# DLRM tower in raw Bass: producer semaphores given an initial credit with waits re-based, id reload ordered through the transposes, and one output store at the end

A Trainium2 kernel in raw Bass, reviewed for correctness before it was run.

## The reference

~~~python
import numpy as np
import jax
import jax.numpy as jnp
def _softmax(x, axis=-1):
    return jax.nn.softmax(x, axis=axis)
def _gelu(x):
    return jax.nn.gelu(x, approximate=True)
def _silu(x):
    return jax.nn.silu(x)
def _sigmoid(x):
    return jax.nn.sigmoid(x)
def _layernorm(x, axis=-1, eps=1e-05):
    m = jnp.mean(x, axis=axis, keepdims=True)
    v = jnp.var(x, axis=axis, keepdims=True)
    return (x - m) / jnp.sqrt(v + eps)
def _scatter_add(tgt, idx, src, axis=0):
    return tgt.at[idx].add(src)
def _segment_sum(src, seg, n):
    return jax.ops.segment_sum(src, seg, n)
kernel_name = 'mk_dlrm_tower_d1_rec_r8_63a06d'
def setup_inputs(seed: int=0):
    np.random.seed(seed)
    _w = jnp.asarray
    def _rec_inputs():
        import jax
        import jax.numpy as jnp
        _tk = jax.random.key(seed)
        ids = jnp.stack([jax.random.randint(jax.random.fold_in(_tk, 200 + f), (2048,), 0, v, jnp.int32) for f, v in enumerate([1250, 1250, 1250, 1000, 1250, 1000, 125000, 1250, 1250, 1250, 12500, 12500, 12500, 1250, 12500, 1250, 12500, 1000, 12500, 1000, 1000, 12500, 12500, 1250, 1000, 1000])], axis=1)
        tbl_0 = 0.05 * jax.random.normal(jax.random.fold_in(_tk, 500 + 0), (1250, 128), jnp.float32)
        tbl_1 = 0.05 * jax.random.normal(jax.random.fold_in(_tk, 500 + 1), (1250, 128), jnp.float32)
        tbl_2 = 0.05 * jax.random.normal(jax.random.fold_in(_tk, 500 + 2), (1250, 128), jnp.float32)
        tbl_3 = 0.05 * jax.random.normal(jax.random.fold_in(_tk, 500 + 3), (1000, 128), jnp.float32)
        tbl_4 = 0.05 * jax.random.normal(jax.random.fold_in(_tk, 500 + 4), (1250, 128), jnp.float32)
        tbl_5 = 0.05 * jax.random.normal(jax.random.fold_in(_tk, 500 + 5), (1000, 128), jnp.float32)
        tbl_6 = 0.05 * jax.random.normal(jax.random.fold_in(_tk, 500 + 6), (125000, 128), jnp.float32)
        tbl_7 = 0.05 * jax.random.normal(jax.random.fold_in(_tk, 500 + 7), (1250, 128), jnp.float32)
        tbl_8 = 0.05 * jax.random.normal(jax.random.fold_in(_tk, 500 + 8), (1250, 128), jnp.float32)
        tbl_9 = 0.05 * jax.random.normal(jax.random.fold_in(_tk, 500 + 9), (1250, 128), jnp.float32)
        tbl_10 = 0.05 * jax.random.normal(jax.random.fold_in(_tk, 500 + 10), (12500, 128), jnp.float32)
        tbl_11 = 0.05 * jax.random.normal(jax.random.fold_in(_tk, 500 + 11), (12500, 128), jnp.float32)
        tbl_12 = 0.05 * jax.random.normal(jax.random.fold_in(_tk, 500 + 12), (12500, 128), jnp.float32)
        tbl_13 = 0.05 * jax.random.normal(jax.random.fold_in(_tk, 500 + 13), (1250, 128), jnp.float32)
        tbl_14 = 0.05 * jax.random.normal(jax.random.fold_in(_tk, 500 + 14), (12500, 128), jnp.float32)
        tbl_15 = 0.05 * jax.random.normal(jax.random.fold_in(_tk, 500 + 15), (1250, 128), jnp.float32)
        tbl_16 = 0.05 * jax.random.normal(jax.random.fold_in(_tk, 500 + 16), (12500, 128), jnp.float32)
        tbl_17 = 0.05 * jax.random.normal(jax.random.fold_in(_tk, 500 + 17), (1000, 128), jnp.float32)
        tbl_18 = 0.05 * jax.random.normal(jax.random.fold_in(_tk, 500 + 18), (12500, 128), jnp.float32)
        tbl_19 = 0.05 * jax.random.normal(jax.random.fold_in(_tk, 500 + 19), (1000, 128), jnp.float32)
        tbl_20 = 0.05 * jax.random.normal(jax.random.fold_in(_tk, 500 + 20), (1000, 128), jnp.float32)
        tbl_21 = 0.05 * jax.random.normal(jax.random.fold_in(_tk, 500 + 21), (12500, 128), jnp.float32)
        tbl_22 = 0.05 * jax.random.normal(jax.random.fold_in(_tk, 500 + 22), (12500, 128), jnp.float32)
        tbl_23 = 0.05 * jax.random.normal(jax.random.fold_in(_tk, 500 + 23), (1250, 128), jnp.float32)
        tbl_24 = 0.05 * jax.random.normal(jax.random.fold_in(_tk, 500 + 24), (1000, 128), jnp.float32)
        tbl_25 = 0.05 * jax.random.normal(jax.random.fold_in(_tk, 500 + 25), (1000, 128), jnp.float32)
        _rk = jax.random.fold_in(_tk, 7)
        r_dense_x = -0.000514642 + 1.00011 * jax.random.normal(jax.random.fold_in(_rk, 101), (2048, 128), jnp.float32)
        W_top1 = 0.0456912 * jax.random.normal(jax.random.fold_in(_tk, 801), (479, 512), jnp.float32)
        W_top2 = 0.0441942 * jax.random.normal(jax.random.fold_in(_tk, 802), (512, 256), jnp.float32)
        W_top3 = 0.0625 * jax.random.normal(jax.random.fold_in(_tk, 803), (256, 1), jnp.float32)
        b_top1 = jnp.zeros((512,), jnp.float32)
        b_top2 = jnp.zeros((256,), jnp.float32)
        return (r_dense_x, ids, tbl_0, tbl_1, tbl_2, tbl_3, tbl_4, tbl_5, tbl_6, tbl_7, tbl_8, tbl_9, tbl_10, tbl_11, tbl_12, tbl_13, tbl_14, tbl_15, tbl_16, tbl_17, tbl_18, tbl_19, tbl_20, tbl_21, tbl_22, tbl_23, tbl_24, tbl_25, W_top1, b_top1, W_top2, b_top2, W_top3)
    r_dense_x, ids, tbl_0, tbl_1, tbl_2, tbl_3, tbl_4, tbl_5, tbl_6, tbl_7, tbl_8, tbl_9, tbl_10, tbl_11, tbl_12, tbl_13, tbl_14, tbl_15, tbl_16, tbl_17, tbl_18, tbl_19, tbl_20, tbl_21, tbl_22, tbl_23, tbl_24, tbl_25, W_top1, b_top1, W_top2, b_top2, W_top3 = _rec_inputs()
    def _L0_rec_setup():
        import jax, jax.numpy as jnp
        import numpy as np
        F = 26
        D = 128
        B = 2048
        _TRIU_I, _TRIU_J = np.triu_indices(F + 1, k=1)
        _TRIU_I = jnp.asarray(_TRIU_I)
        _TRIU_J = jnp.asarray(_TRIU_J)
        key = jax.random.key(seed)
        k1, k2 = jax.random.split(key)
        sparse_x = jax.random.normal(k1, (B, F, D), dtype=jnp.float32)
        dense_x = jax.random.normal(k2, (B, D), dtype=jnp.float32)
        return {'sparse_x': sparse_x, 'dense_x': dense_x}
    _L0_rec_all = _L0_rec_setup()
    _L0_rec_in = {k: v for k, v in _L0_rec_all.items() if k in ()}
    del _L0_rec_all
    return {'r_dense_x': r_dense_x, 'ids': ids, 'tbl_0': tbl_0, 'tbl_1': tbl_1, 'tbl_2': tbl_2, 'tbl_3': tbl_3, 'tbl_4': tbl_4, 'tbl_5': tbl_5, 'tbl_6': tbl_6, 'tbl_7': tbl_7, 'tbl_8': tbl_8, 'tbl_9': tbl_9, 'tbl_10': tbl_10, 'tbl_11': tbl_11, 'tbl_12': tbl_12, 'tbl_13': tbl_13, 'tbl_14': tbl_14, 'tbl_15': tbl_15, 'tbl_16': tbl_16, 'tbl_17': tbl_17, 'tbl_18': tbl_18, 'tbl_19': tbl_19, 'tbl_20': tbl_20, 'tbl_21': tbl_21, 'tbl_22': tbl_22, 'tbl_23': tbl_23, 'tbl_24': tbl_24, 'tbl_25': tbl_25, 'W_top1': W_top1, 'b_top1': b_top1, 'W_top2': W_top2, 'b_top2': b_top2, 'W_top3': W_top3}
def reference(r_dense_x, ids, tbl_0, tbl_1, tbl_2, tbl_3, tbl_4, tbl_5, tbl_6, tbl_7, tbl_8, tbl_9, tbl_10, tbl_11, tbl_12, tbl_13, tbl_14, tbl_15, tbl_16, tbl_17, tbl_18, tbl_19, tbl_20, tbl_21, tbl_22, tbl_23, tbl_24, tbl_25, W_top1, b_top1, W_top2, b_top2, W_top3):
    import jax
    import jax.numpy as jnp
    def _L0_rec_ref(sparse_x, dense_x):
        import jax, jax.numpy as jnp
        import numpy as np
        F = 26
        D = 128
        B = 2048
        _TRIU_I, _TRIU_J = np.triu_indices(F + 1, k=1)
        _TRIU_I = jnp.asarray(_TRIU_I)
        _TRIU_J = jnp.asarray(_TRIU_J)
        combined = jnp.concatenate([sparse_x, dense_x[:, None, :]], axis=1)
        interact = jnp.einsum('bfd,bgd->bfg', combined, combined)
        return interact[:, _TRIU_I, _TRIU_J]
    e = jnp.stack([tbl_0[ids[:, 0]], tbl_1[ids[:, 1]], tbl_2[ids[:, 2]], tbl_3[ids[:, 3]], tbl_4[ids[:, 4]], tbl_5[ids[:, 5]], tbl_6[ids[:, 6]], tbl_7[ids[:, 7]], tbl_8[ids[:, 8]], tbl_9[ids[:, 9]], tbl_10[ids[:, 10]], tbl_11[ids[:, 11]], tbl_12[ids[:, 12]], tbl_13[ids[:, 13]], tbl_14[ids[:, 14]], tbl_15[ids[:, 15]], tbl_16[ids[:, 16]], tbl_17[ids[:, 17]], tbl_18[ids[:, 18]], tbl_19[ids[:, 19]], tbl_20[ids[:, 20]], tbl_21[ids[:, 21]], tbl_22[ids[:, 22]], tbl_23[ids[:, 23]], tbl_24[ids[:, 24]], tbl_25[ids[:, 25]]], axis=1)
    z = _L0_rec_ref(e, r_dense_x)
    z = z.reshape(z.shape[0], -1)
    h = jnp.concatenate([z, r_dense_x], axis=1)
    h = jnp.maximum(h @ W_top1 + b_top1, 0.0)
    h = jnp.maximum(h @ W_top2 + b_top2, 0.0)
    y = h @ W_top3
    return y
_drawn_inputs = setup_inputs
def setup_inputs(seed=0):
    import zlib
    import numpy as np
    out = dict(_drawn_inputs(seed))
    spreads = {'b_top1': (0.0, 0.1), 'b_top2': (0.0, 0.1)}
    factors = {}
    for name, (base, spread) in spreads.items():
        noise = np.random.default_rng([zlib.crc32(name.encode()), seed]).standard_normal(out[name].shape)
        drawn = base * np.exp(spread * noise) if base else spread * noise
        out[name] = jnp.asarray(drawn.astype(out[name].dtype))
    for name, factor in factors.items():
        out[name] = (out[name] * factor).astype(out[name].dtype)
    return out
~~~

## The kernel before

This version passed the check below.

~~~python
from contextlib import ExitStack
import concourse.bass as bass
from concourse import mybir
from concourse.alu_op_type import AluOpType as ALU
F32 = mybir.dt.float32
I32 = mybir.dt.int32
ACT = mybir.ActivationFunctionType
P = 128
TILES = 4
SLOTS = 32
QUAD = 4
BANK = 512
def build(nc, dense_t, ids, tables, w1, b1, w2, b2, w3, out):
    nf = len(tables)
    feats = nf + 1
    batch = dense_t.shape[1]
    n_super = TILES * P
    supers = batch // n_super
    groups = P // QUAD
    groups_super = n_super // QUAD
    assert groups_super == P and batch % n_super == 0
    pairs = feats * (feats - 1) // 2
    kz = 117
    n_kz = pairs // kz
    assert kz * n_kz == pairs
    d1, d2 = w1.shape[1], w2.shape[1]
    m1, m2 = d1 // P, d2 // P
    turn_groups = [list(range(f, min(f + 4, nf))) for f in range(0, nf, 4)]
    n_turn = len(turn_groups)
    assert (n_turn * TILES) % 2 == 0
    per_bank = BANK // (QUAD * feats)
    per_fill = 2 * per_bank
    n_gram = groups // per_fill
    assert n_gram * per_fill == groups and n_gram % 2 == 0
    pair_start = [q * feats - q * (q + 1) // 2 for q in range(feats)]
    col_groups = [list(range(q, min(q + 4, feats - 1))) for q in range(0, feats - 1, 4)]
    n_cols = len(col_groups)
    tail = ([("cols", g) for g in range(n_cols)] + [("zt", k) for k in range(n_kz)]
            + [("h1", m) for m in range(m1)] + [("h2", m) for m in range(m2)] + [("y", 0)])
    tail_bank = {key: j % 2 for j, key in enumerate(tail)}
    tail_nth = {key: j // 2 for j, key in enumerate(tail)}
    tail_per = [len([j for j in range(len(tail)) if j % 2 == b]) for b in range(2)]
    with ExitStack() as ctx:
        def sb(name, shape, dt=F32):
            return ctx.enter_context(nc.sbuf_tensor(name, shape, dt))
        def psum(name, shape):
            return ctx.enter_context(nc.psum_tensor(name, shape, F32))
        def sem(name):
            return ctx.enter_context(nc.semaphore(name))
        ident = sb("ident", [P, P])
        ids_sb = [sb(f"ids_sb{k}", [P, nf], I32) for k in range(TILES)]
        raw = [sb(f"raw{k}", [P, nf, P]) for k in range(TILES)]
        xt = [sb(f"xt{k}", [P, P, SLOTS]) for k in range(TILES)]
        dense_sb = sb("dense_sb", [P, batch])
        gram = sb("gram", [P, groups_super, feats])
        z = sb("z", [P, QUAD, pairs])
        zt = sb("zt", [P, n_kz, n_super])
        h1 = sb("h1", [P, m1, n_super])
        h2 = sb("h2", [P, m2, n_super])
        y = sb("y", [1, n_super])
        w1z_sb = sb("w1z_sb", [P, n_kz, d1])
        w1d_sb = sb("w1d_sb", [P, d1])
        w2_sb = sb("w2_sb", [P, m1, d2])
        w3_sb = sb("w3_sb", [P, m2])
        b1_sb = sb("b1_sb", [P, m1])
        b2_sb = sb("b2_sb", [P, m2])
        turn_ps = [psum(f"turn_ps{b}", [P, BANK]) for b in range(2)]
        gram_ps = [psum(f"gram_ps{b}", [P, 2, BANK]) for b in range(2)]
        tail_ps = [psum(f"tail_ps{b}", [P, BANK]) for b in range(2)]
        ident_ready = sem("ident_ready")
        dense_in = sem("dense_in")
        slots_opened = sem("slots_opened")
        ids_opened = sem("ids_opened")
        ids_in = [sem(f"ids_in{k}") for k in range(TILES)]
        rows_in = [[sem(f"rows_in{k}_{g}") for g in range(n_turn)] for k in range(TILES)]
        weights_in = sem("weights_in")
        ident_zero = sem("ident_zero")
        pad_ready = sem("pad_ready")
        turn_full = [sem(f"turn_full{k}") for k in range(TILES)]
        turn_copied = [sem(f"turn_copied{b}") for b in range(2)]
        dense_copied = sem("dense_copied")
        gram_full = sem("gram_full")
        gram_act = [sem(f"gram_act{b}") for b in range(2)]
        gram_dve = [sem(f"gram_dve{b}") for b in range(2)]
        tail_full = {kind: sem(f"{kind}_full") for kind in ("cols", "zt", "h1", "h2", "y")}
        tail_copied = [sem(f"tail_copied{b}") for b in range(2)]
        y_stored = sem("y_stored")
        block = ctx.enter_context(nc.Block())
        def turn_copy(eng, copy, T, k, g):
            n = n_turn * k + g
            fs = turn_groups[g]
            eng.wait_ge(turn_full[k], T * n_turn + (g + 1))
            src = turn_ps[n % 2][:, 0:len(fs) * P].rearrange("p (f b) -> p b f", b=P)
            copy(xt[k][:, :, fs[0]:fs[-1] + 1], src).then_inc(turn_copied[n % 2], 1)
        def gram_copy(eng, copy, done, quads, T, k, n):
            m = n_gram * k + n
            eng.wait_ge(gram_full, T * (n_gram * TILES) + (m + 1))
            if m == 0:
                eng.wait_ge(tail_full["cols"], T * n_cols)
            g0 = groups * k + per_fill * n
            for s in quads:
                rows = slice(32 * s, 32 * s + 32)
                src = gram_ps[m % 2][rows, :, 0:per_bank * QUAD * feats].rearrange(
                    "p b (g c) -> p b g c", g=per_bank)[:, :, :, s * feats:(s + 1) * feats]
                dst = gram[rows, g0:g0 + per_fill, :].rearrange("p (b g) c -> p b g c", b=2)
                last = copy(dst, src)
            last.then_inc(done[m % 2], 1)
        def tail_wait(eng, key, T):
            kind, j = key
            eng.wait_ge(tail_full[kind], T * len([1 for other in tail if other[0] == kind]) + (j + 1))
        def tail_copies(eng, copy, bias_relu, bank, T):
            for key in tail:
                if tail_bank[key] != bank:
                    continue
                kind, j = key
                tail_wait(eng, key, T)
                ps = tail_ps[bank]
                if kind == "cols":
                    for c, q in enumerate(col_groups[j]):
                        n = feats - 1 - q
                        src = ps[:, c * P:(c + 1) * P].rearrange("g (s p) -> g s p", s=QUAD)[:, :, q + 1:feats]
                        last = copy(z[:, :, pair_start[q]:pair_start[q] + n], src)
                elif kind == "zt":
                    src = ps[0:kz, :].rearrange("p (s g) -> p g s", s=QUAD)
                    last = copy(zt[0:kz, j, :].rearrange("p (g s) -> p g s", s=QUAD), src)
                elif kind == "h1":
                    last = bias_relu(h1[:, j, :], ps[:, :], b1_sb[:, j:j + 1])
                elif kind == "h2":
                    last = bias_relu(h2[:, j, :], ps[:, :], b2_sb[:, j:j + 1])
                else:
                    eng.wait_ge(y_stored, 16 * T)
                    last = copy(y[:, :], ps[0:1, :])
                last.then_inc(tail_copied[bank], 1)
        @block.sync
        def _(sp):
            def load_ids(k, T):
                for g in range(n_turn):
                    sp.wait_ge(rows_in[k][g], T * (16 * len(turn_groups[g])))
                    sp.sem_inc(ids_opened, 1)
                sp.dma_start(ids_sb[k][:, :], ids[:, bass.ds(T * TILES + k, 1), :].rearrange(
                    "p o f -> p (o f)")).then_inc(ids_in[k], 16)
            for k in range(TILES):
                sp.dma_start(ids_sb[k][:, :], ids[:, k, :]).then_inc(ids_in[k], 16)
            sp.dma_start(dense_sb[:, :], dense_t).then_inc(dense_in, 16)
            sp.dma_start(w1z_sb[0:kz, :, :], w1[0:pairs, :].rearrange("(k p) n -> p k n", p=kz)).then_inc(weights_in, 16)
            sp.dma_start(w1d_sb[:, :], w1[pairs:pairs + P, :]).then_inc(weights_in, 16)
            sp.dma_start(w2_sb[:, :, :], w2.rearrange("(k p) n -> p k n", p=P)).then_inc(weights_in, 16)
            sp.dma_start(w3_sb[:, :], w3).then_inc(weights_in, 16)
            sp.dma_start(b1_sb[:, :], b1).then_inc(weights_in, 16)
            sp.dma_start(b2_sb[:, :], b2).then_inc(weights_in, 16)
            with sp.Fori(1, supers) as T:
                for k in range(TILES):
                    load_ids(k, T)
        @block.gpsimd
        def _(pool):
            nc.gpsimd.memset(ident[:, :], 0.0).then_inc(ident_zero, 1)
            pool.wait_ge(ident_zero, 1)
            nc.gpsimd.affine_select(out=ident[:, :], in_=ident[:, :], compare_op=ALU.not_equal, fill=1.0, base=0,
                                    pattern=[[-1, P]], channel_multiplier=1).then_inc(ident_ready, 1)
            with pool.Fori(0, supers) as T:
                for k in range(TILES):
                    pool.wait_ge(ids_in[k], (T + 1) * 16)
                    pool.wait_ge(turn_full[k], T * n_turn)
                    pool.sem_inc(slots_opened, 1)
                    for g, fs in enumerate(turn_groups):
                        for f in fs:
                            nc.gpsimd.indirect_dma_start(
                                out=raw[k][:, f, :], out_offset=None, in_=tables[f],
                                in_offset=bass.IndirectOffsetOnAxis(ap=ids_sb[k][:, f:f + 1], axis=0),
                            ).then_inc(rows_in[k][g], 16)
        @block.tensor
        def _(pe):
            def turn_rows(T, k, g):
                n = n_turn * k + g
                pe.wait_ge(rows_in[k][g], (T + 1) * (16 * len(turn_groups[g])))
                pe.wait_ge(turn_copied[n % 2], T * (n_turn * TILES // 2) + n // 2)
                for c, f in enumerate(turn_groups[g]):
                    last = nc.tensor.transpose(turn_ps[n % 2][:, c * P:(c + 1) * P], raw[k][:, f, :], ident[:, :])
                last.then_inc(turn_full[k], 1)
            def products(T, k, n):
                m = n_gram * k + n
                for done in (gram_act, gram_dve):
                    pe.wait_ge(done[m % 2], T * (n_gram * TILES // 2) + m // 2)
                for g in range(per_fill):
                    b = (per_fill * n + g) * QUAD
                    col = (g % per_bank) * QUAD * feats
                    last = nc.tensor.matmul(gram_ps[m % 2][:, g // per_bank, col:col + QUAD * feats],
                                            xt[k][:, b:b + QUAD, :].rearrange("p b f -> p (b f)"),
                                            xt[k][:, b:b + QUAD, 0:feats], start=True, stop=True)
                last.then_inc(gram_full, 1)
            def tail_free(key, T):
                b = tail_bank[key]
                pe.wait_ge(tail_copied[b], T * tail_per[b] + tail_nth[key])
            def tail_has(kind, T):
                for b in range(2):
                    nth = [tail_nth[key] for key in tail if key[0] == kind and tail_bank[key] == b]
                    if nth:
                        pe.wait_ge(tail_copied[b], T * tail_per[b] + (max(nth) + 1))
            def mlp(T):
                for key in tail:
                    kind, j = key
                    ps = tail_ps[tail_bank[key]]
                    if j == 0:
                        if kind == "cols":
                            for b in range(2):
                                for done in (gram_act, gram_dve):
                                    pe.wait_ge(done[b], (T + 1) * (n_gram * TILES // 2))
                        elif kind == "zt":
                            tail_has("cols", T)
                        elif kind == "h1":
                            tail_has("zt", T)
                            pe.wait_ge(weights_in, 6 * 16)
                            pe.wait_ge(dense_in, 16)
                        elif kind == "h2":
                            tail_has("h1", T)
                        else:
                            tail_has("h2", T)
                    tail_free(key, T)
                    if kind == "cols":
                        for c, q in enumerate(col_groups[j]):
                            last = nc.tensor.transpose(ps[:, c * P:(c + 1) * P], gram[:, :, q], ident[:, :])
                    elif kind == "zt":
                        for s in range(QUAD):
                            last = nc.tensor.transpose(ps[0:kz, s * P:(s + 1) * P], z[:, s, j * kz:(j + 1) * kz],
                                                       ident[:, :])
                    elif kind == "h1":
                        w = slice(j * P, (j + 1) * P)
                        nc.tensor.matmul(ps[:, :], w1d_sb[:, w], dense_sb[:, bass.ds(T * n_super, n_super)],
                                         start=True, stop=False)
                        for c in range(n_kz):
                            last = nc.tensor.matmul(ps[:, :], w1z_sb[0:kz, c, w], zt[0:kz, c, :],
                                                    start=False, stop=(c == n_kz - 1))
                    elif kind == "h2":
                        for c in range(m1):
                            last = nc.tensor.matmul(ps[:, :], w2_sb[:, c, j * P:(j + 1) * P], h1[:, c, :],
                                                    start=(c == 0), stop=(c == m1 - 1))
                    else:
                        for c in range(m2):
                            last = nc.tensor.matmul(ps[0:1, :], w3_sb[:, c:c + 1], h2[:, c, :],
                                                    start=(c == 0), stop=(c == m2 - 1))
                    last.then_inc(tail_full[kind], 1)
            pe.wait_ge(ident_ready, 1)
            with pe.Fori(0, supers) as T:
                for k in range(TILES):
                    for g in range(n_turn):
                        turn_rows(T, k, g)
                    done = n_turn * (k + 1)
                    pe.wait_ge(turn_copied[0], T * (n_turn * TILES // 2) + (done + 1) // 2)
                    pe.wait_ge(turn_copied[1], T * (n_turn * TILES // 2) + done // 2)
                    pe.wait_ge(dense_copied, T * TILES + (k + 1))
                    pe.wait_ge(pad_ready, 1)
                    for n in range(n_gram):
                        products(T, k, n)
                mlp(T)
        def copies(eng, copy, T, k, bank):
            for g in range(n_turn):
                if (n_turn * k + g) % 2 == bank:
                    turn_copy(eng, copy, T, k, g)
        @block.scalar
        def _(act):
            copy = nc.scalar.copy
            act.wait_ge(dense_in, 16)
            act.wait_ge(weights_in, 6 * 16)
            with act.Fori(0, supers) as T:
                for k in range(TILES):
                    copies(act, copy, T, k, 0)
                    copy(xt[k][:, :, nf], dense_sb[:, bass.ds(T * n_super + k * P, P)]).then_inc(dense_copied, 1)
                    for n in range(n_gram):
                        gram_copy(act, copy, gram_act, (0, 1), T, k, n)
                tail_copies(act, copy, lambda o, i, b: nc.scalar.activation(o, i, ACT.Relu, bias=b), 0, T)
                act.wait_ge(tail_copied[0], (T + 1) * tail_per[0])
                act.dma_start(out[:, bass.ds(T * n_super, n_super)], y[:, :]).then_inc(y_stored, 16)
            act.wait_ge(y_stored, supers * 16)
        @block.vector
        def _(dve):
            copy = nc.vector.tensor_copy
            for k in range(TILES):
                last = nc.vector.memset(xt[k][:, :, feats:], 0.0)
            last.then_inc(pad_ready, 1)
            dve.wait_ge(weights_in, 6 * 16)
            with dve.Fori(0, supers) as T:
                for k in range(TILES):
                    copies(dve, copy, T, k, 1)
                    for n in range(n_gram):
                        gram_copy(dve, copy, gram_dve, (2, 3), T, k, n)
                tail_copies(dve, copy, lambda o, i, b: nc.vector.tensor_scalar(o, i, b, 0.0, ALU.add, ALU.max), 1, T)
def kernel(**inputs):
    import numpy as np
    import concourse.bacc as bacc
    from concourse.bass_utils import run_bass_kernel_spmd
    nf = inputs["ids"].shape[1]
    batch = inputs["ids"].shape[0]
    arrays = {
        "dense_t": inputs["r_dense_x"].T,
        "ids": np.asarray(inputs["ids"]).reshape(batch // P, P, nf).transpose(1, 0, 2),
        "w1": inputs["W_top1"],
        "b1": np.asarray(inputs["b_top1"]).reshape(-1, P).T,
        "w2": inputs["W_top2"],
        "b2": np.asarray(inputs["b_top2"]).reshape(-1, P).T,
        "w3": np.asarray(inputs["W_top3"]).reshape(-1, P).T,
    }
    for f in range(nf):
        arrays[f"tbl_{f}"] = inputs[f"tbl_{f}"]
    arrays = {n: np.ascontiguousarray(a) for n, a in arrays.items()}
    nc = bacc.Bacc("TRN2", target_bir_lowering=False, num_devices=1)
    ap = {n: nc.dram_tensor(f"in_{n}", a.shape, mybir.dt.from_np(a.dtype), kind="ExternalInput").ap()
          for n, a in arrays.items()}
    y = nc.dram_tensor("y_out", (1, batch), F32, kind="ExternalOutput").ap()
    build(nc, ap["dense_t"], ap["ids"], [ap[f"tbl_{f}"] for f in range(nf)], ap["w1"], ap["b1"], ap["w2"],
          ap["b2"], ap["w3"], y)
    r = run_bass_kernel_spmd(nc, [{f"in_{n}": a for n, a in arrays.items()}], core_ids=[0])
    return r.results[0]["y_out"].reshape(batch, 1)
~~~

## The change

Every semaphore that grants a buffer or announces a PSUM fill, `gram_full` excepted, starts with one credit, added by the engine that owns it. All waits on those semaphores are raised by the same constant, so even the first trip waits on a real increment. The id reload now waits on the tile's transposes instead of on seven gather semaphores. The result row stays in SBUF for the whole batch and leaves in a single store, which removes the wait on a store from each trip.

~~~diff
--- before.py
+++ after.py
@@ -6,8 +6,9 @@
 I32 = mybir.dt.int32
 ACT = mybir.ActivationFunctionType
 P = 128
 TILES = 4
+CREDIT = 1
 SLOTS = 32
 QUAD = 4
 BANK = 512
 def build(nc, dense_t, ids, tables, w1, b1, w2, b2, w3, out):
@@ -56,9 +57,9 @@
         z = sb("z", [P, QUAD, pairs])
         zt = sb("zt", [P, n_kz, n_super])
         h1 = sb("h1", [P, m1, n_super])
         h2 = sb("h2", [P, m2, n_super])
-        y = sb("y", [1, n_super])
+        y = sb("y", [1, batch])
         w1z_sb = sb("w1z_sb", [P, n_kz, d1])
         w1d_sb = sb("w1d_sb", [P, d1])
         w2_sb = sb("w2_sb", [P, m1, d2])
         w3_sb = sb("w3_sb", [P, m2])
@@ -88,16 +89,16 @@
         block = ctx.enter_context(nc.Block())
         def turn_copy(eng, copy, T, k, g):
             n = n_turn * k + g
             fs = turn_groups[g]
-            eng.wait_ge(turn_full[k], T * n_turn + (g + 1))
+            eng.wait_ge(turn_full[k], T * n_turn + (g + 1 + CREDIT))
             src = turn_ps[n % 2][:, 0:len(fs) * P].rearrange("p (f b) -> p b f", b=P)
             copy(xt[k][:, :, fs[0]:fs[-1] + 1], src).then_inc(turn_copied[n % 2], 1)
         def gram_copy(eng, copy, done, quads, T, k, n):
             m = n_gram * k + n
             eng.wait_ge(gram_full, T * (n_gram * TILES) + (m + 1))
             if m == 0:
-                eng.wait_ge(tail_full["cols"], T * n_cols)
+                eng.wait_ge(tail_full["cols"], T * n_cols + CREDIT)
             g0 = groups * k + per_fill * n
             for s in quads:
                 rows = slice(32 * s, 32 * s + 32)
                 src = gram_ps[m % 2][rows, :, 0:per_bank * QUAD * feats].rearrange(
@@ -106,9 +107,9 @@
                 last = copy(dst, src)
             last.then_inc(done[m % 2], 1)
         def tail_wait(eng, key, T):
             kind, j = key
-            eng.wait_ge(tail_full[kind], T * len([1 for other in tail if other[0] == kind]) + (j + 1))
+            eng.wait_ge(tail_full[kind], T * len([1 for other in tail if other[0] == kind]) + (j + 1 + CREDIT))
         def tail_copies(eng, copy, bias_relu, bank, T):
             for key in tail:
                 if tail_bank[key] != bank:
                     continue
@@ -127,17 +128,15 @@
                     last = bias_relu(h1[:, j, :], ps[:, :], b1_sb[:, j:j + 1])
                 elif kind == "h2":
                     last = bias_relu(h2[:, j, :], ps[:, :], b2_sb[:, j:j + 1])
                 else:
-                    eng.wait_ge(y_stored, 16 * T)
-                    last = copy(y[:, :], ps[0:1, :])
+                    last = copy(y[:, bass.ds(T * n_super, n_super)], ps[0:1, :])
                 last.then_inc(tail_copied[bank], 1)
         @block.sync
         def _(sp):
             def load_ids(k, T):
-                for g in range(n_turn):
-                    sp.wait_ge(rows_in[k][g], T * (16 * len(turn_groups[g])))
-                    sp.sem_inc(ids_opened, 1)
+                sp.wait_ge(turn_full[k], T * n_turn + CREDIT)
+                sp.sem_inc(ids_opened, 1)
                 sp.dma_start(ids_sb[k][:, :], ids[:, bass.ds(T * TILES + k, 1), :].rearrange(
                     "p o f -> p (o f)")).then_inc(ids_in[k], 16)
             for k in range(TILES):
                 sp.dma_start(ids_sb[k][:, :], ids[:, k, :]).then_inc(ids_in[k], 16)
@@ -159,9 +158,9 @@
                                     pattern=[[-1, P]], channel_multiplier=1).then_inc(ident_ready, 1)
             with pool.Fori(0, supers) as T:
                 for k in range(TILES):
                     pool.wait_ge(ids_in[k], (T + 1) * 16)
-                    pool.wait_ge(turn_full[k], T * n_turn)
+                    pool.wait_ge(turn_full[k], T * n_turn + CREDIT)
                     pool.sem_inc(slots_opened, 1)
                     for g, fs in enumerate(turn_groups):
                         for f in fs:
                             nc.gpsimd.indirect_dma_start(
@@ -172,16 +171,16 @@
         def _(pe):
             def turn_rows(T, k, g):
                 n = n_turn * k + g
                 pe.wait_ge(rows_in[k][g], (T + 1) * (16 * len(turn_groups[g])))
-                pe.wait_ge(turn_copied[n % 2], T * (n_turn * TILES // 2) + n // 2)
+                pe.wait_ge(turn_copied[n % 2], T * (n_turn * TILES // 2) + (n // 2 + CREDIT))
                 for c, f in enumerate(turn_groups[g]):
                     last = nc.tensor.transpose(turn_ps[n % 2][:, c * P:(c + 1) * P], raw[k][:, f, :], ident[:, :])
                 last.then_inc(turn_full[k], 1)
             def products(T, k, n):
                 m = n_gram * k + n
                 for done in (gram_act, gram_dve):
-                    pe.wait_ge(done[m % 2], T * (n_gram * TILES // 2) + m // 2)
+                    pe.wait_ge(done[m % 2], T * (n_gram * TILES // 2) + (m // 2 + CREDIT))
                 for g in range(per_fill):
                     b = (per_fill * n + g) * QUAD
                     col = (g % per_bank) * QUAD * feats
                     last = nc.tensor.matmul(gram_ps[m % 2][:, g // per_bank, col:col + QUAD * feats],
@@ -189,23 +188,23 @@
                                             xt[k][:, b:b + QUAD, 0:feats], start=True, stop=True)
                 last.then_inc(gram_full, 1)
             def tail_free(key, T):
                 b = tail_bank[key]
-                pe.wait_ge(tail_copied[b], T * tail_per[b] + tail_nth[key])
+                pe.wait_ge(tail_copied[b], T * tail_per[b] + (tail_nth[key] + CREDIT))
             def tail_has(kind, T):
                 for b in range(2):
                     nth = [tail_nth[key] for key in tail if key[0] == kind and tail_bank[key] == b]
                     if nth:
-                        pe.wait_ge(tail_copied[b], T * tail_per[b] + (max(nth) + 1))
+                        pe.wait_ge(tail_copied[b], T * tail_per[b] + (max(nth) + 1 + CREDIT))
             def mlp(T):
                 for key in tail:
                     kind, j = key
                     ps = tail_ps[tail_bank[key]]
                     if j == 0:
                         if kind == "cols":
                             for b in range(2):
                                 for done in (gram_act, gram_dve):
-                                    pe.wait_ge(done[b], (T + 1) * (n_gram * TILES // 2))
+                                    pe.wait_ge(done[b], T * (n_gram * TILES // 2) + (n_gram * TILES // 2 + CREDIT))
                         elif kind == "zt":
                             tail_has("cols", T)
                         elif kind == "h1":
                             tail_has("zt", T)
@@ -238,16 +237,18 @@
                         for c in range(m2):
                             last = nc.tensor.matmul(ps[0:1, :], w3_sb[:, c:c + 1], h2[:, c, :],
                                                     start=(c == 0), stop=(c == m2 - 1))
                     last.then_inc(tail_full[kind], 1)
+            for full in turn_full + list(tail_full.values()):
+                pe.sem_inc(full, CREDIT)
             pe.wait_ge(ident_ready, 1)
             with pe.Fori(0, supers) as T:
                 for k in range(TILES):
                     for g in range(n_turn):
                         turn_rows(T, k, g)
                     done = n_turn * (k + 1)
-                    pe.wait_ge(turn_copied[0], T * (n_turn * TILES // 2) + (done + 1) // 2)
-                    pe.wait_ge(turn_copied[1], T * (n_turn * TILES // 2) + done // 2)
+                    pe.wait_ge(turn_copied[0], T * (n_turn * TILES // 2) + ((done + 1) // 2 + CREDIT))
+                    pe.wait_ge(turn_copied[1], T * (n_turn * TILES // 2) + (done // 2 + CREDIT))
                     pe.wait_ge(dense_copied, T * TILES + (k + 1))
                     pe.wait_ge(pad_ready, 1)
                     for n in range(n_gram):
                         products(T, k, n)
@@ -258,8 +259,10 @@
                     turn_copy(eng, copy, T, k, g)
         @block.scalar
         def _(act):
             copy = nc.scalar.copy
+            for done in (turn_copied[0], gram_act[0], gram_act[1], tail_copied[0]):
+                act.sem_inc(done, CREDIT)
             act.wait_ge(dense_in, 16)
             act.wait_ge(weights_in, 6 * 16)
             with act.Fori(0, supers) as T:
                 for k in range(TILES):
@@ -267,17 +270,19 @@
                     copy(xt[k][:, :, nf], dense_sb[:, bass.ds(T * n_super + k * P, P)]).then_inc(dense_copied, 1)
                     for n in range(n_gram):
                         gram_copy(act, copy, gram_act, (0, 1), T, k, n)
                 tail_copies(act, copy, lambda o, i, b: nc.scalar.activation(o, i, ACT.Relu, bias=b), 0, T)
-                act.wait_ge(tail_copied[0], (T + 1) * tail_per[0])
-                act.dma_start(out[:, bass.ds(T * n_super, n_super)], y[:, :]).then_inc(y_stored, 16)
-            act.wait_ge(y_stored, supers * 16)
+            act.wait_ge(tail_copied[0], supers * tail_per[0] + CREDIT)
+            act.dma_start(out, y[:, :]).then_inc(y_stored, 16)
+            act.wait_ge(y_stored, 16)
         @block.vector
         def _(dve):
             copy = nc.vector.tensor_copy
             for k in range(TILES):
                 last = nc.vector.memset(xt[k][:, :, feats:], 0.0)
             last.then_inc(pad_ready, 1)
+            for done in (turn_copied[1], gram_dve[0], gram_dve[1], tail_copied[1]):
+                dve.sem_inc(done, CREDIT)
             dve.wait_ge(weights_in, 6 * 16)
             with dve.Fori(0, supers) as T:
                 for k in range(TILES):
                     copies(dve, copy, T, k, 1)
~~~

## The check

The check is the build for the chip, then a run in the instruction-level simulator with its race detector on. The run must end, and the outputs must be finite and agree with the reference within bounds. The ways it can end:

A. it passes
B. a data race: two accesses to the same memory (SBUF, PSUM or DRAM) that nothing orders, a PSUM bank conflict among them
C. a semaphore race: a wait that different increments can meet, or an increment or clear that is not ordered with a wait and can change what the wait sees
D. deadlock or hang: instructions wait on each other for ever, whether the build finds the cycle, the simulator stops, or the run times out
E. NaN or inf turns up in an output or on the way
F. wrong values: finite, but they differ from the reference by more than the check allows
G. a read of memory that was never written or still holds another tile's data, or an access out of bounds
H. the build refuses the kernel: no space, an operand or instruction that the hardware rules do not allow, or a check of the builder such as low-precision accumulation
I. the chip stops the program with an error

## The review, before the run

The main risk is a credited semaphore with an unshifted wait, or a shifted wait on an uncredited semaphore. Either gives a lost fill or a hang. The derived constants are n_turn = 7, n_gram = 4, n_cols = 7, 17 tail steps (9 on bank 0, 8 on bank 1) and supers = 4.

**Credits.**
- PE adds one to `turn_full[0..3]` and the five `tail_full`.
- ACT adds one to `turn_copied[0]`, `gram_act[0]`, `gram_act[1]` and `tail_copied[0]`.
- DVE adds one to `turn_copied[1]`, `gram_dve[0]`, `gram_dve[1]` and `tail_copied[1]`.
- Each is the engine that makes all later increments of that semaphore. `copies` selects by bank, and the `y` step has index 16, hence bank 0 and ACT.

**Waits on them.**
- `turn_full` is awaited in `turn_copy`, `load_ids` and the Pool loop, all shifted.
- `tail_full` is awaited in `gram_copy` and `tail_wait`, both shifted.
- `turn_copied` is awaited in `turn_rows` and twice before the products, all shifted. At k=0, done=7 needs 4+1 and 3+1.
- `gram_act` and `gram_dve` are awaited in `products` and at `cols`. The latter is T*8+8+1, the old (T+1)*8 plus one.
- `tail_copied` is awaited in `tail_free`, `tail_has` and the final ACT wait, all shifted.
- `gram_full`, `dense_copied`, `pad_ready`, `rows_in`, `ids_in` and `y_stored` get no credit and no shift.

**Deadlock.** PE adds its credits before `pe.wait_ge(ident_ready, 1)`. ACT adds its own before `dense_in`, and DVE before `weights_in`. No credit stands behind a wait. Pool's first wait is `turn_full[k]` >= 1, met by PE's opening instructions.

**Ambiguous waits.** A threshold of 1 is met by the credit alone. The next increment always lies downstream: a turn copy needs a transpose, which needs `turn_copied` >= 1. DVE's `sem_inc` may fire before its memsets finish, but its credits only open PSUM buffers. The padding is still guarded by `pe.wait_ge(pad_ready, 1)`.

**Id reload.** This place deserves the least trust. `ids_sb[k]` is read by gathers that signal `rows_in[k][g]`. SP now waits only on `turn_full[k]` >= 7T+1. That count needs all seven transpose groups of trip T-1. Each group followed `pe.wait_ge(rows_in[k][g], (T + 1) * (16 * len(turn_groups[g])))`, the full count for all its gathers. The order is gather, PE, SP: transitive but complete. Pool already relies on the same chain for the overwrite of `raw[k]`. The next `ids_in` increment is likewise ordered behind Pool's earlier wait. The `sem_inc(ids_opened, 1)` between wait and DMA is kept.

**Result row.** `y` is written at `bass.ds(T * n_super, n_super)`, four disjoint ranges of 512 covering 2048, so dropping the `y_stored` wait is sound. The final wait is 4*9+1 = 37, exactly the total of `tail_copied[0]`. The DMA therefore reads only landed, written data. One store adds 16, and `act.wait_ge(y_stored, 16)` matches.

**Loss of ACT's per-trip wait.** Its next writes still wait on PE. `xt` waits on `turn_full`; `gram` on `gram_full` and `cols`. `z`, `zt`, `h1` and `h2` wait on the next `tail_full`. PE's own trip T+1 `tail_free` includes the y copy of trip T. The dense column write follows a turn copy of the same tile, and every k has an even n.

**Space.** `y` grows from 2 to 8 KiB per partition. The sum is about 186,300 bytes (raw 53,248, xt 65,536, gram 13,824 and the rest), below the roughly 208 KiB that the Trainium skill's SBUF page gives as usable on trn2. PSUM stays at 2+4+2 = 8 banks.

**Operands and numerics.** ACT already used a loop-offset slice of `dense_sb` as an input; here the same form is an output in SBUF. The arithmetic is unchanged.

What remains open is whether the race detector accepts a sequencer increment and engine increments on one semaphore. Program order on one engine covers it, because the credit comes first.

Chances: A 89%, B 3%, C 3%, D 2%, E 0.5%, F 0.5%, G 0.5%, H 1%, I 0.5%.

Forecast: A

## The result

The version passed the check.

## Which parts matter

Each of these was run through the same check:

- the change without its part at lines 137 to 176 (from `for g in range(n_turn):`) of the kernel before: failed with a data race ("PsumBankConflict: PSUM bank conflict (core 0): PE WRITE(turn_ps0) and the earlier Activation READ(turn_ps0) both use PSUM bank 0, partitions 0-31, and nothing orders them: the earlier instruction is Activation instruction #1 and engine PE is only synchronized with Activation instructions through #0. Two engines may not access one 2048-byte PSUM bank within the same 32-partition quadrant at the same time, reads included and whether or not their bytes overlap (here partitions 0-127 on Activation and 0-127 on PE): the bank is one single-ported RAM per parti")
- the change without its part at lines 207 to 249 (from `pe.wait_ge(done[b], (T + 1) * (n_gram * TILES // 2))`) of the kernel before: deadlocked ("DeadlockException: Deadlock detected! / simulate(): machine quiescent with 7 timeline(s) still parked — deadlock: /   core 0 I-1009: parked on SemWait { wait: SyncWait { sync_type: semaphore, id: 139, ant_name: Some("turn_full0"), wait_mode: sem_ge_reg, wait_value: None, wait_reg: Some("Activation_tmp_1006") }, receive_overhead_ns: 8 }")
- the change without its part at lines 262 to 280 (from `act.wait_ge(dense_in, 16)`) of the kernel before: was refused by the build ("AssertionError: in_.size() = 2048, out.size() = 512 in_.shape = (1, 2048), out.shape = (1, 512) /   line 310, in kernel: build(nc, ap["dense_t"], ap["ids"], [ap[f"tbl_{f}"] for f in range(nf)], ap["w1"], ap["b1"], ap["w2"], /   line 260, in build: @block.scalar")

## Why

The version holds because every credited semaphore gets exactly one extra increment and every wait on it asks for exactly one more. With 7 turn groups, 4 gram fills per tile, 17 tail steps and 4 trips, each threshold carried over is the old one plus one, and the id reload's new wait on `turn_full[k]` includes the credit.

**Turn banks.** PE refills `turn_ps[n % 2]` behind `pe.wait_ge(turn_copied[n % 2], T * (n_turn * TILES // 2) + (n // 2 + CREDIT))`. At T=0, n=2 this asks for 2: ACT's credit plus its real copy of fill 0. With lines 137 to 176 left out, the same wait asks for 1, and the credit alone meets it. PE may then write bank 0 before ACT has read fill 0. The run reported "PE WRITE(turn_ps0) and the earlier Activation READ(turn_ps0) both use PSUM bank 0" and "nothing orders them", which is that slip. The part left out also holds the Pool wait and the id reload, so this run does not test those two separately.

**PE's credits.** `pe.sem_inc(full, CREDIT)` stands before any PE wait. With lines 207 to 249 left out, the five `tail_full` and four `turn_full` semaphores start at zero while their waits stay raised. In code order, Pool waits for `turn_full[0]` >= 1 before its first gather. PE waits for `rows_in[0][0]` before its first transpose, and only PE's transposes raise `turn_full[0]`. Pool therefore waits for PE and PE waits for Pool. The tool printed "machine quiescent with 7 timeline(s) still parked" and named an Activation wait on `turn_full0`. The Pool–PE cycle is read from the code, since the other parked waits are not printed. The part left out also holds the `cols` wait and the two `turn_copied` waits before the products, which without it ask for one less and so cannot cause the hang.

**Result row.** `y` is now `[1, batch]`, each trip writes `y[:, bass.ds(T * n_super, n_super)]`, and one store follows the loop. With lines 262 to 280 left out, the per-trip store met the wide `y`, and the build refused it: "in_.size() = 2048, out.size() = 512". The final wait, `supers * tail_per[0] + CREDIT`, is 4*9+1 = 37, the total ever reached. A threshold of 36 could pass with the last copy still outstanding (not run).

**ACT and DVE credits.** These were in that same part, so the build error hid what their absence would do. By the count, PE's first transpose would wait for `turn_copied[0]` >= 1, which only a later ACT copy could raise (not run).

**Id reload.** SP overwrites `ids_sb[k]` after `turn_full[k]` reaches 7T+1. Those 7T transpose groups each followed the full `rows_in` count of their gathers, so every gather that read the old ids had ended. PE cannot raise the count further in trip T until this reload and Pool's gathers have happened. The passing run, with its race detector on, accepts this order.

**Gram reuse.** `eng.wait_ge(tail_full["cols"], T * n_cols + CREDIT)` asks for 8 at T=1. Left at 7, the credit would stand in for the last column step in this wait. By the code the `gram_full` wait before it would still order the rewrite, because PE reaches the products of trip 1 only after `mlp` of trip 0 has waited for every column copy (not run).

**Not settled.** No run removed a single shift, the reload change alone, or the ACT and DVE credits alone. No timing is shown, so any gain from the credits or the single store is unproved.

## On a chip

The Trainium skill's PSUM page says a sequencer instruction waits only for earlier engine instructions to be dispatched, so on a chip DVE's credits may land while its memsets still run. The code allows for this, because the credits only open PSUM buffers and the padding has its own `pad_ready` increment on the last memset. No chip run is shown.

## The review in hindsight

The forecast of a pass was right. The deciding step was the list that paired each credited semaphore with all its waits and found none left at the old threshold. The run without lines 137 to 176 shows what one group of unshifted waits costs: a bank conflict on `turn_ps0`.

"No credit stands behind a wait" was the second deciding step. With PE's credits gone, the run deadlocked, and Pool's first wait on `turn_full`, which the review said was "met by PE's opening instructions", is the place where the code closes the cycle. The review called it Pool's first wait, but the `ident_zero` and `ids_in` waits come before it.

The reload was named as the place deserving least trust and closed through the chain gather, PE, SP, which the pass confirms. The open question about sequencer and engine increments on one semaphore is also answered for the simulator, which accepted both.

The review checked the single store by counts and by range. It did not say that the width of `y` and the form of the store must change together, which the build refusal later showed. That is an omission rather than a mistake.

## What to carry to other kernels

When a semaphore is given an initial credit, list every wait on it across all engines and check that each threshold rose by the same amount. An unshifted wait can let the credit stand in for a real completion, and the run that left PE's `turn_copied` refill wait and Pool's `turn_full` wait unshifted showed a PSUM bank conflict. Check also that each credit is issued before any wait that depends on it, since the run without PE's credits deadlocked. When a buffer is widened, change its producer slice and its store together, because the build refused the mixed form.
